# A change to a kernel

A Trainium2 kernel in Tile for eight cores. Each change is traced through the code before it is run; then its result is given, and at the end why.

## The inputs

From the reference program:

~~~python
kernel_name = 'mk_seq_preln_d1_jaxref_r4_4f9719'
~~~

The reference program's inputs, by name, type and shape, before any split over the cores:

~~~text
L0_attn_x: bfloat16 [8, 512, 256]
L0_attn_Wq: bfloat16 [256, 256]
L0_attn_bq: bfloat16 [256]
L0_attn_Wk: bfloat16 [256, 256]
L0_attn_bk: bfloat16 [256]
L0_attn_Wv: bfloat16 [256, 256]
L0_attn_bv: bfloat16 [256]
L0_attn_Wo: bfloat16 [256, 256]
L0_attn_bo: bfloat16 [256]
L0_ffn_gate_w: bfloat16 [16, 256]
L0_ffn_Wg: bfloat16 [16, 1024, 256]
L0_ffn_Wu: bfloat16 [16, 1024, 256]
L0_ffn_Wd: bfloat16 [16, 256, 1024]
L0_ffn_Sg: bfloat16 [512, 256]
L0_ffn_Su: bfloat16 [512, 256]
L0_ffn_Sd: bfloat16 [256, 512]
~~~

## The kernel

This version passes the check below.

~~~python
import numpy as np
import ml_dtypes
from concourse import mybir
import concourse.bass as bass
AF = mybir.ActivationFunctionType
ALU = mybir.AluOpType
AX = mybir.AxisListType
BF = mybir.dt.bfloat16
F32 = mybir.dt.float32
I32 = mybir.dt.int32
ALL = ("core_a", "core_b", "hbm")
RG = [list(range(8))]
NEG = -1.0e30
ROW = 144
T_SEARCH = 16
PASSES = 4
def input_shard_spec():
    return {
        "L0_attn_x": (ALL, None, None),
        "L0_ffn_Wg": (ALL, None, None),
        "L0_ffn_Wu": (ALL, None, None),
        "L0_ffn_Wd": (ALL, None, None),
    }
def _const_tables():
    p = np.arange(128)[:, None]
    cols, off = {"A": [], "B": [], "C": []}, {}
    def put(tb, name, a):
        off[name] = (tb, sum(c.shape[1] for c in cols[tb]), a.shape[1])
        cols[tb].append(a.astype(np.float32))
    put("A", "ident", (p == np.arange(128)[None]).astype(np.float32))
    put("A", "bm", (p // 16 == np.arange(8)[None]).astype(np.float32))
    put("A", "bm4", ((p % 64) // 16 == np.arange(4)[None]).astype(np.float32))
    put("A", "e0", np.repeat((p == 0), 16, 1).astype(np.float32))
    put("A", "ones", np.ones((128, 128)))
    c = np.arange(130)[None]
    r = p % 64
    band = np.where(c < 65, (c == 0) | (c - 1 >= r), (c == 65) | (c - 66 <= r))
    for name in ("mid", "0", "3"):
        hs = []
        for half in range(2):
            ok = band
            if name == "0":
                ok = ok & ~((c == 0) & ((half == 0) | (r == 0)))
                if half == 0:
                    ok = ok & ~((c > 0) & (c < 65))
            if name == "3" and half == 1:
                ok = ok & ~(c > 65)
            hs.append(np.where(ok, 0, NEG))
        put("B", "ms_" + name, np.concatenate(hs, 1))
    vb = np.zeros((128, 272))
    for i in range(16):
        vb[i, i * 17:(i + 1) * 17] = 1
    put("B", "vbm", vb)
    put("C", "tri", (p < np.arange(128)[None]).astype(np.float32))
    put("C", "pcol", p.astype(np.float32))
    put("C", "iv", np.repeat(np.arange(32), 64)[None].repeat(128, 0))
    put("C", "iu", np.repeat(np.arange(16), 64)[None].repeat(128, 0))
    put("C", "jj", np.tile(np.arange(32), 2)[None].repeat(128, 0))
    return {k: np.concatenate(v, 1).astype(ml_dtypes.bfloat16) for k, v in cols.items()}, off
def kernel(tc, ins, outs):
    nc = tc.nc
    V, S, G, PE = nc.vector, nc.scalar, nc.gpsimd, nc.tensor
    ET = mybir.EngineType
    x_in = ins["L0_attn_x"]
    out = outs[0]
    tabs, off = _const_tables()
    ctab = {k: nc.inline_tensor(v, name="ctab" + k) for k, v in tabs.items()}
    fio = np.zeros((128, 2 * T_SEARCH), np.float32)
    fio[:] = np.tile(np.arange(T_SEARCH), 2)[None]
    ftab = nc.inline_tensor(fio, name="ftab")
    em = np.zeros((8, 128, 2, 16), np.float32)
    for c in range(8):
        for e in range(2):
            em[c, :, e, 2 * c + e] = 1.0
    etab = nc.inline_tensor(em.reshape(8, 128, 32), name="etab")
    pid = nc.sync.partition_id()
    from contextlib import ExitStack
    with ExitStack() as st:
        sb = st.enter_context(tc.tile_pool(name="sb", bufs=1))
        wk = st.enter_context(tc.tile_pool(name="wk", bufs=2))
        ps = st.enter_context(tc.tile_pool(name="ps", bufs=1, space=bass.MemoryType.PSUM))
        dr = st.enter_context(tc.tile_pool(name="dr", bufs=1, space=bass.MemoryType.DRAM))
        def T(shape, dt, name):
            return sb.tile(shape, dt, name=name)
        def psS():
            return ps.tile([128, 2, 512], F32, name="psS", tag="S", bufs=3)
        psP = psS
        def psX(dt=F32):
            return ps.tile([128, 512 if dt == F32 else 1024], dt, name="psX", tag="mx", bufs=1)
        def psO(dt=F32):
            return ps.tile([128, 512 if dt == F32 else 1024], dt, name="psO", tag="O", bufs=1)
        def psM(dt=F32):
            flip[0] ^= 1
            return psX(dt) if flip[0] else psO(dt)
        flip = [0]
        S.preload_act_table_set("natural_log_exp_and_others")
        xt = T([128, 4, 256], BF, "xt")
        W = {n: T([128, 2, 256], BF, n) for n in ("Wq", "Wk", "Wv", "Wo")}
        cts = {k: T([128, v.shape[1]], BF, "ct" + k) for k, v in tabs.items()}
        bqc = T([128, 2], BF, "bqc")
        brow = T([1, 2, 256], BF, "brow")
        gw = T([16, 256], BF, "gw")
        ft = T([128, 2 * T_SEARCH], F32, "ft")
        emask = T([128, 2, 16], F32, "emask")
        def ldw(eng, n):
            eng.dma_start(out=W[n][:], in_=ins["L0_attn_" + n].rearrange("(k p) d -> p k d", p=128))
        nc.sync.dma_start(out=xt[:], in_=x_in[0].rearrange("(t p) d -> p t d", p=128))
        S.dma_start(out=cts["A"][:], in_=ctab["A"][:])
        ldw(nc.sync, "Wk")
        ldw(S, "Wq")
        nc.sync.dma_start(out=bqc[:], in_=ins["L0_attn_bq"][:].rearrange("(g p) -> p g", p=128))
        ldw(nc.sync, "Wv")
        S.dma_start(out=cts["B"][:], in_=ctab["B"][:])
        for i, n in enumerate(("bv", "bo")):
            nc.sync.dma_start(out=brow[:, i, :], in_=ins["L0_attn_" + n][:].unsqueeze(0))
        ldw(nc.sync, "Wo")
        nc.sync.dma_start(out=gw[:], in_=ins["L0_ffn_gate_w"][:])
        nc.sync.dma_start(out=ft[:], in_=ftab[:])
        nc.sync.dma_start(out=emask[:].rearrange("p a b -> p (a b)"), in_=etab[bass.ds(pid, 1)].rearrange("o p c -> (o p) c"))
        def C(name, rows=128):
            tb, o, n = off[name]
            return cts[tb][0:rows, o:o + n]
        ident, ones = C("ident"), C("ones")
        iof = ft[:, 0:2 * T_SEARCH]
        SgT = T([128, 2, 512], BF, "SgT")
        SuT = T([128, 2, 512], BF, "SuT")
        SdT = T([128, 4, 256], BF, "SdT")
        WgT = [T([128, 2, 1024], BF, f"WgT{e}") for e in range(2)]
        WuT = [T([128, 2, 1024], BF, f"WuT{e}") for e in range(2)]
        WdT = [T([128, 8, 256], BF, f"WdT{e}") for e in range(2)]
        ctr = dr.tile([8, 4, 128, 256], BF, name="ctr")
        ctr_flat = ctr[:].rearrange("r t p d -> (r t p d)").rearrange("(a p f) -> a p f", p=128, f=2048)
        zz = T([128, 2048], BF, "zz")
        late = [(SgT, ins["L0_ffn_Sg"][:]), (SuT, ins["L0_ffn_Su"][:]), (SdT, ins["L0_ffn_Sd"][:])]
        for e in range(2):
            late += [(WgT[e], ins["L0_ffn_Wg"][e]), (WuT[e], ins["L0_ffn_Wu"][e]), (WdT[e], ins["L0_ffn_Wd"][e])]
        def late_dma(n):
            for _ in range(n):
                if late:
                    a, b = late.pop(0)
                    nc.sync.dma_start_transpose(out=a[:], in_=b)
        def late_zero(a):
            nc.sync.dma_start(out=ctr_flat[a], in_=zz[:])
        KT = T([128, 2, 512], BF, "KT")
        KM = T([128, 2, 4, 640], BF, "KM")
        eps = T([128, 1], F32, "eps")
        Q016 = T([128, 48], BF, "Q016")
        Va = T([128, 4, 272], BF, "Va")
        Vs = T([128, 5, 272], BF, "Vs")
        VR = T([128, 2, 4, 16, 17], BF, "VR")
        cb = T([128, 6], F32, "cb")
        V.memset(eps[:], 1e-5)
        G.tensor_copy(cb[:, 2:6], C("bm4"))
        G.tensor_scalar(cb[:, 0:2], bqc[:], 0.25, None, op0=ALU.mult)
        G.memset(KM[:, :, :, 0:64], 0.0); G.memset(KM[:, :, :, 576:640], 0.0)
        G.memset(Q016[:], 0.0)
        G.memset(VR[:], 0.0)
        G.memset(zz[:], 0.0)
        G.memset(Va[:].rearrange("p t (h d) -> p t h d", d=17)[:, :, :, 16:17], 1.0)
        G.memset(Vs[0:64, 0, :], 0.0); G.memset(Vs[64:128, 4, :], 0.0)
        man = st.enter_context(ExitStack())
        man.enter_context(tc.manual_schedule(engines={ET.PE, ET.Activation, ET.DVE, ET.SP}))
        late_dma(6)
        wz = T([128, 512], BF, "wz")
        V.memset(wz[:], 0.0)
        pw_ = psX()
        for _ in range(12):
            PE.matmul(pw_[:], lhsT=wz[:, 0:128], rhs=wz[:], start=True, stop=True)
        def layernorm_stats(src, mv, t, pfx):
            s6 = wk.tile([128, 6], F32, name=pfx + "s6")
            V.bn_stats(s6[:], src)
            V.bn_aggr(mv[:, t, :], s6[:])
        def rstd_of(mv, rstd, sl):
            l = wk.tile([128, 4], F32, name="lnv")
            S.activation(l[:, sl], mv[:, sl, 1], AF.Ln, bias=eps[:])
            S.activation(rstd[:, sl], l[:, sl], AF.Exp, scale=-0.5)
        mv1, rs1 = T([128, 4, 2], F32, "mv1"), T([128, 4], F32, "rs1")
        xn = T([128, 4, 256], BF, "xn")
        for t in range(4):
            layernorm_stats(xt[:, t, :], mv1, t, "a")
            rstd_of(mv1, rs1, slice(t, t + 1))
        for t in range(4):
            V.tensor_scalar(xn[:, t, :], xt[:, t, :], mv1[:, t, 0:1], rs1[:, t:t + 1], op0=ALU.subtract, op1=ALU.mult)
        xnT = T([128, 2, 512], BF, "xnT")
        pt = psM(BF)
        for t in range(4):
            for k in range(2):
                PE.transpose(pt[:, k * 512 + t * 128:k * 512 + t * 128 + 128], xn[:, t, k * 128:(k + 1) * 128], ident)
        V.tensor_copy(xnT[:].rearrange("p k t -> p (k t)"), pt[:])
        QT = T([128, 2, 512], BF, "QT")
        orow = C("ones", 1)
        def qk(g):
            pq = psP()
            for which, n in enumerate(("Wk", "Wq")):
                for k in range(2):
                    PE.matmul(pq[:, which, :], lhsT=W[n][:, k, g * 128:(g + 1) * 128], rhs=xnT[:, k, :], start=(k == 0), stop=(k == 1))
            S.activation(KT[:, g, :], pq[:, 0, :], AF.Copy)
            S.activation(QT[:, g, :], pq[:, 1, :], AF.Identity, scale=0.25, bias=cb[:, g:g + 1])
        def kmask(g, r0):
            for r in range(r0, r0 + 2):
                V.tensor_scalar(KM[:, g, r, 64:576], KT[:, g, :], cb[:, 2 + r:3 + r], None, op0=ALU.mult)
        va4, vs4 = Va[:].rearrange("p t (h d) -> p t h d", d=17), Vs[:].rearrange("p t (h d) -> p t h d", d=17)
        def vproj(tp):
            pv = psP()
            for ti in range(2):
                t = 2 * tp + ti
                for k in range(2):
                    PE.matmul(pv[:, ti, 0:256], lhsT=xnT[:, k, t * 128:(t + 1) * 128], rhs=W["Wv"][:, k, :], start=(k == 0), stop=False)
                PE.matmul(pv[:, ti, 0:256], lhsT=orow, rhs=brow[:, 0, :], start=False, stop=True)
            S.activation(va4[:, 2 * tp:2 * tp + 2, :, 0:16], pv[:, :, 0:256].rearrange("p t (h d) -> p t h d", d=16), AF.Copy)
        def vshift():
            nc.sync.dma_start(out=Vs[0:64, 1:5, :], in_=Va[64:128, 0:4, :])
            nc.sync.dma_start(out=Vs[64:128, 0:4, :], in_=Va[0:64, 0:4, :])
            G.tensor_copy(VR[0:64, 1, 0:3, 0::2], va4[0:64, 1:4, 0::2])
            G.tensor_copy(VR[64:128, 0, 1:4, 1::2], va4[64:128, 0:3, 1::2])
            G.tensor_copy(VR[0:64, 0, :, 0::2], vs4[0:64, 1:5, 0::2])
            G.tensor_copy(VR[64:128, 1, :, 1::2], vs4[64:128, 0:4, 1::2])
        bm = C("bm")
        V0 = T([16, 272], BF, "V0")
        m0, l0, rl0 = T([16, 1], F32, "m0"), T([16, 1], F32, "l0"), T([16, 1], F32, "rl0")
        P0 = T([16, 512], BF, "P0")
        P0T = T([128, 64], BF, "P0T")
        T0 = T([16, 272], BF, "T0")
        row0 = T([1, 272], BF, "row0")
        gwT = T([128, 2, 16], BF, "gwT")
        sgw = T([128, 16], F32, "sgw")
        def pre_v0():
            pv0 = psX()
            PE.matmul(pv0[0:16, 0:272], lhsT=C("e0"), rhs=Va[:, 0], start=True, stop=True)
            V.tensor_tensor(V0[:], pv0[0:16, 0:272], C("vbm", 16), op=ALU.mult)
        def pre_a():
            V.tensor_tensor(Q016[:].rearrange("p (g x) -> p g x", x=24)[:, :, 0:8], QT[:, :, 0:1].to_broadcast([128, 2, 8]), bm.unsqueeze(1).to_broadcast([128, 2, 8]), op=ALU.mult)
        def pre_b():
            p = psX()
            for g in range(2):
                PE.matmul(p[0:16, :], lhsT=Q016[:, g * 16:(g + 1) * 16], rhs=KT[:, g, :], start=(g == 0), stop=(g == 1))
            V.tensor_reduce(m0[:], p[0:16, :], axis=AX.X, op=ALU.max, negate=True)
            S.activation(P0[:], p[0:16, :], AF.Exp, bias=m0[:], accum_out=l0[:])
            V.reciprocal(rl0[:], l0[:])
        def pre_c():
            p = psX(BF)
            for kb in range(4):
                PE.transpose(p[:, kb * 16:(kb + 1) * 16], P0[:, kb * 128:(kb + 1) * 128], ident[0:16, 0:16])
            V.tensor_copy(P0T[:], p[:, 0:64])
        def pre_d():
            p = psX()
            for kb in range(4):
                PE.matmul(p[0:16, 0:272], lhsT=P0T[:, kb * 16:(kb + 1) * 16], rhs=Va[:, kb], start=(kb == 0), stop=(kb == 3))
            V.scalar_tensor_tensor(T0[:], p[0:16, 0:272], rl0[:], C("vbm", 16), op0=ALU.mult, op1=ALU.mult)
        def pre_e():
            p = psX()
            PE.matmul(p[0:1, 0:272], lhsT=ones[0:16, 0:1], rhs=T0[:], start=True, stop=True)
            V.tensor_copy(row0[:], p[0:1, 0:272])
        def pre_gw():
            pgw = psX(BF)
            for k in range(2):
                PE.transpose(pgw[:, 16 * k:16 * k + 16], gw[:, k * 128:(k + 1) * 128], ident[0:16, 0:16])
            V.tensor_copy(gwT[:].rearrange("p k e -> p (k e)"), pgw[:, 0:32])
        def pre_sgw():
            p = psX()
            for k in range(2):
                PE.matmul(p[:, 0:16], lhsT=ones, rhs=gwT[:, k, :], start=(k == 0), stop=(k == 1))
            V.tensor_copy(sgw[:], p[:, 0:16])
        Sp, nms, sgs, ls, PTs, Os, pgTs = {}, {}, {}, {}, {}, {}, {}
        def s_chunk(c):
            b, q4 = c // 4, c % 4
            G8, j0 = q4 // 2, 2 * (q4 % 2)
            if q4 == 0:
                nms[b] = wk.tile([128, 16], F32, name="nm")
                sgs[b] = wk.tile([128, 16], F32, name="sg")
            mk = C("ms_0" if b == 0 else ("ms_3" if b == 3 else "ms_mid")).rearrange("p (h a c) -> p h a c", h=2, c=65)
            p = psS()
            Sp[c] = p
            for hf in range(2):
                for i in range(2):
                    PE.matmul(p[64 * hf:64 * hf + 64, i, :].rearrange("p (j a c) -> p j a c", j=2, c=128)[:, :, :, 0:65],
                              lhsT=ident[64 * i:64 * i + 64, 64 * i:64 * i + 64], rhs=mk[64 * i:64 * i + 64, hf].unsqueeze(1).to_broadcast([64, 2, 2, 65]),
                              start=True, stop=False, skip_group_check=True, tile_position=(64 * i, 64 * hf))
            for j in range(2):
                for hf in range(2):
                    for i in range(2):
                        k0 = 128 * b + 64 * hf
                        PE.matmul(p[64 * hf:64 * hf + 64, i, j * 256 + 1:j * 256 + 193],
                                  lhsT=QT[64 * i:64 * i + 64, G8, k0:k0 + 64], rhs=KM[64 * i:64 * i + 64, G8, j0 + j, k0:k0 + 192],
                                  start=False, stop=True, skip_group_check=True, tile_position=(64 * i, 64 * hf))
            for i in range(2):
                PE.matmul(p[:, i, 0:512:256], lhsT=QT[64 * i:64 * i + 64, G8, 128 * b:128 * b + 128], rhs=KM[64 * i:64 * i + 64, G8, j0:j0 + 2, 64],
                          start=False, stop=True, skip_group_check=True, tile_position=(64 * i, 0))
            nm, sg = [t[b][:, 8 * G8:8 * G8 + 8].rearrange("p (i x) -> p i x", x=4)[:, :, j0:j0 + 2] for t in (nms, sgs)]
            V.tensor_reduce(nm, p[:].rearrange("p i (j c) -> p i j c", c=256)[:, :, :, 0:193], axis=AX.X, op=ALU.max, negate=True)
            V.tensor_tensor(sg, p[:, :, 0:512:256], nm, op=ALU.add)
        def e_chunk(c):
            b, q4 = c // 4, c % 4
            P = wk.tile([128, 768], BF, name="P", bufs=3)
            for rr in range(4):
                i, j = rr // 2, rr % 2
                h = 8 * (q4 // 2) + 2 * (q4 % 2) + 4 * i + j
                S.activation(P[:, rr * 192:(rr + 1) * 192], Sp[c][:, i, j * 256 + 1:j * 256 + 193], AF.Exp, bias=nms[b][:, h:h + 1])
            PT = wk.tile([128, 6, 128], BF, name="PT", bufs=4)
            PTs[c] = PT
            if c < 14:
                nc.sync.dma_start_transpose(out=PT[:], in_=P[:])
            else:
                Pl[c] = P
            if q4 == 3:
                pgb = wk.tile([128, 16], BF, name="pgb")
                S.activation(pgb[:], sgs[b][:], AF.Exp)
                pgTs[b] = pgb
        def p_tr(c):
            p = ps.tile([128, 2, 1024], BF, name="psS", tag="S", bufs=3)
            for i in range(6):
                PE.transpose(p[:, i // 3, (i % 3) * 128:(i % 3 + 1) * 128], Pl[c][:, i * 128:(i + 1) * 128], ident)
            V.tensor_copy(PTs[c][:, 0:3, :].rearrange("p a q -> p (a q)"), p[:, 0, 0:384])
            if c == 14:
                V.tensor_copy(PTs[c][:, 3:6, :].rearrange("p a q -> p (a q)"), p[:, 1, 0:384])
            else:
                S.activation(PTs[c][:, 3:6, :].rearrange("p a q -> p (a q)"), p[:, 1, 0:384], AF.Copy)
        Pl = {}
        def pg_fin(b):
            p = psX(BF)
            PE.transpose(p[0:16, 0:128], pgTs[b][:], ident)
            t = wk.tile([16, 128], BF, name="pgT")
            V.tensor_copy(t[:], p[0:16, 0:128])
            pgTs[b] = t
        def pv_chunk(c):
            b, q4 = c // 4, c % 4
            PT = PTs[c]
            if q4 == 0:
                Os[b] = psO()
            O = Os[b]
            for pr in range(2):
                he = 8 * (q4 // 2) + 2 * (q4 % 2) + 4 * pr
                ho = he + 1
                ce, co = slice(he * 17, he * 17 + 17), slice(ho * 17, ho * 17 + 17)
                for hf in range(2):
                    vt = Vs[:, b] if hf == 0 else Va[:, b]
                    PE.matmul(O[64 * hf:64 * hf + 64, ce], lhsT=PT[:, 3 * pr, 64 * hf:64 * hf + 64], rhs=vt[:, ce], start=(q4 == 0 and pr == 0), stop=True, skip_group_check=True, tile_position=(0, 64 * hf))
                for hf in range(2):
                    vt = Va[:, b] if hf == 0 else Vs[:, b + 1]
                    PE.matmul(O[64 * hf:64 * hf + 64, co], lhsT=PT[:, 3 * pr + 2, 64 * hf:64 * hf + 64], rhs=vt[:, co], start=False, stop=True, skip_group_check=True, tile_position=(0, 64 * hf))
                for hf in range(2):
                    PE.matmul(O[64 * hf:64 * hf + 64, he * 17:he * 17 + 34], lhsT=PT[:, 3 * pr + 1, 64 * hf:64 * hf + 64], rhs=VR[:, hf, b, he:he + 2].rearrange("p h d -> p (h d)"), start=False, stop=True, skip_group_check=True, tile_position=(0, 64 * hf))
            if q4 == 3:
                PE.matmul(O[:, 0:272], lhsT=pgTs[b][:], rhs=V0[:], start=False, stop=True, skip_group_check=True)
        x1 = T([128, 4, 256], F32, "x1")
        mv2, rs2 = T([128, 4, 2], F32, "mv2"), T([128, 4], F32, "rs2")
        xr = T([128, 4, ROW], F32, "xr")
        xn2T = T([128, 2, 512], BF, "xn2T")
        sc = T([128, 4, 16], F32, "sc")
        scs = T([128, 8, 4, 2], F32, "scs")
        ons, ots, los = {}, {}, {}
        def tail0(b):
            On = wk.tile([128, 256], BF, name="On")
            O3 = Os[b][:, 0:272].rearrange("p (h d) -> p h d", d=17)
            rec = wk.tile([128, 16, 1], F32, name="rec")
            V.reciprocal(rec[:], O3[:, :, 16:17])
            V.tensor_tensor(On[:].rearrange("p (h d) -> p h d", d=16), O3[:, :, 0:16], rec[:].to_broadcast([128, 16, 16]), op=ALU.mult)
            if b == 0:
                V.tensor_copy(On[0:1, :].rearrange("p (h d) -> p h d", d=16), row0[:].rearrange("p (h d) -> p h d", d=17)[:, :, 0:16])
            ons[b] = On
        def tail1(b):
            pT = psX(BF)
            for k in range(2):
                PE.transpose(pT[:, k * 128:(k + 1) * 128], ons[b][:, k * 128:(k + 1) * 128], ident)
            OT = wk.tile([128, 2, 128], BF, name="OT")
            cp(b, OT[:].rearrange("p k q -> p (k q)"), pT[:, 0:256])
            ots[b] = OT
        def cp(b, o, i):
            if b < 2:
                V.tensor_copy(o, i)
            else:
                S.activation(o, i, AF.Copy)
        def tail2(b):
            pw = psX()
            PE.matmul(pw[:, 0:256], lhsT=orow, rhs=brow[:, 1, :], start=True, stop=False)
            for k in range(2):
                PE.matmul(pw[:, 0:256], lhsT=ots[b][:, k, :], rhs=W["Wo"][:, k, :], start=False, stop=(k == 1))
            V.tensor_tensor(x1[:, b, :], xt[:, b, :], pw[:, 0:256], op=ALU.add)
            xhi = wk.tile([128, 256], BF, name="xhi")
            xlo = wk.tile([128, 256], BF, name="xlo")
            (S.activation(xhi[:], x1[:, b, :], AF.Copy) if b >= 2 else G.tensor_copy(xhi[:], x1[:, b, :]))
            s6 = wk.tile([128, 6], F32, name="bs6")
            V.bn_stats(s6[:], x1[:, b, :])
            E = V if b >= 2 else G
            E.tensor_tensor(xlo[:], x1[:, b, :], xhi[:], op=ALU.subtract)
            V.bn_aggr(mv2[:, b, :], s6[:])
            rstd_of(mv2, rs2, slice(b, b + 1))
            los[b] = (xhi, xlo)
        def tail3(b):
            px = psX(BF)
            for i, t in enumerate(los[b]):
                for k in range(2):
                    PE.transpose(px[:, 256 * i + k * 128:256 * i + (k + 1) * 128], t[:, k * 128:(k + 1) * 128], ident)
            xT = wk.tile([128, 2, 2, 128], BF, name="xT")
            V.tensor_copy(xT[:].rearrange("p a k q -> p (a k q)"), px[:, 0:512])
            los[b] = xT
        def tail4(b):
            pl = psX()
            for a in range(2):
                for k in range(2):
                    PE.matmul(pl[:, 0:16], lhsT=los[b][:, a, k, :], rhs=gwT[:, k, :], start=(a == 0 and k == 0), stop=(a == 1 and k == 1))
            u = wk.tile([128, 16], F32, name="u")
            V.scalar_tensor_tensor(u[:], sgw[:], mv2[:, b, 0:1], pl[:, 0:16], op0=ALU.mult, op1=ALU.subtract)
            lm, nr = wk.tile([128, 1], F32, name="lm"), wk.tile([128, 1], F32, name="nr")
            V.tensor_scalar(nr[:], rs2[:, b:b + 1], -1.0, None, op0=ALU.mult)
            V.tensor_reduce(lm[:], u[:], axis=AX.X, op=ALU.min)
            V.tensor_tensor(lm[:], lm[:], rs2[:, b:b + 1], op=ALU.mult)
            ex = wk.tile([128, 16], F32, name="ex")
            es = wk.tile([128, 1], F32, name="es")
            S.activation(ex[:], u[:], AF.Exp, bias=lm[:], scale=nr[:], accum_out=es[:])
            er = wk.tile([128, 1], F32, name="er")
            V.reciprocal(er[:], es[:])
            V.tensor_scalar(scs[:, :, b, :], ex[:].rearrange("p (s e) -> p s e", e=2), er[:], None, op0=ALU.mult)
            G.tensor_scalar(xr[:, b, 128:144], ex[:], er[:], None, op0=ALU.mult)
        def tail5(b):
            E = V if b >= 2 else G
            E.tensor_scalar(xr[:, b, 0:128].bitcast(BF), x1[:, b, :], mv2[:, b, 0:1], rs2[:, b:b + 1], op0=ALU.subtract, op1=ALU.mult)
        def tail6(b):
            px = psX(BF)
            for k in range(2):
                PE.transpose(px[:, k * 128:(k + 1) * 128], xr[:, b, k * 64:(k + 1) * 64].bitcast(BF), ident)
            cp(b, xn2T[:, :, 128 * b:128 * b + 128], px[:, 0:256].rearrange("p (k q) -> p k q", q=128))
        PVL = 4
        sched = {}
        def at(step, f, *a):
            sched.setdefault(step, []).append((f, a))
        at(0, kmask, 0, 2)
        at(0, qk, 1)
        at(1, kmask, 1, 0)
        at(1, vproj, 0)
        at(1, vproj, 1)
        at(1, vshift)
        at(1, kmask, 1, 2)
        for i, f in enumerate((pre_a, pre_v0, pre_b, pre_c, pre_d, pre_e, pre_gw, pre_sgw)):
            at(max(2, i + 1), f)
        for i in range(3):
            at(4 + 3 * i, late_dma, 1)
        tl = (tail0, tail1, tail2, tail3, tail4, tail5, tail6)
        for b in range(3):
            at(4 * b + 6, pg_fin, b)
            for i, f in enumerate(tl):
                at(4 * b + 3 + PVL + i + (i > 3), f, b)
        drain = [(e_chunk, 15), (p_tr, 14), (pv_chunk, 12), "tail", (pv_chunk, 13), (pv_chunk, 14), (p_tr, 15), (pg_fin, 3), "tail", (pv_chunk, 15), (tail0, 3), "tail",
                 (tail1, 3), (tail2, 3), "tail", (tail3, 3), (tail4, 3), (tail5, 3), "tail", (tail6, 3), "tail", "tail", "tail"]
        qk(0)
        kmask(0, 0)
        for s in range(16):
            s_chunk(s)
            if 0 <= s - 1:
                e_chunk(s - 1)
            for f, a in sched.get(s, []):
                if not f.__name__.startswith("tail"):
                    f(*a)
            if 0 <= s - PVL:
                pv_chunk(s - PVL)
            for f, a in sched.get(s, []):
                if f.__name__.startswith("tail"):
                    f(*a)
        s = 15
        for d in drain:
            if d == "tail":
                s += 1
                for f, a in sched.get(s, []):
                    f(*a)
            else:
                d[0](d[1])
        nc.sync.dma_start(out=cts["C"][:], in_=ctab["C"][:])
        for i in range(4):
            late_zero(i)
        man.close()
        def xchg(o, i, sems_kind, pat, **kw):
            with tc.collective(replica_groups=RG, shared_outs=[o], sems=1) as cc:
                (recv,) = cc.sems
                inc = cc.remote_dma_broadcast_einops(o, i, remote_sem=recv, **{sems_kind: pat}, **kw)
                cc.wait_inc(recv, inc, acquire=[o])
        scr = T([128, 8, 8], F32, "scr")
        xchg(scr[:], scs[:].rearrange("p s t e -> p s (t e)"), "rearrange", "R p S k -> S p R k")
        xg = dr.tile([8, 4, 128, ROW], F32, name="xg")
        xchg(xg[:], xr[:], "repeat", "R p t d -> S R t p d")
        base = T([128, 4, 256], F32, "base")
        hs = T([128, 4, 512], BF, "hs")
        for m in range(4):
            p = psP()
            for k in range(2):
                PE.matmul(p[:, 0, :], lhsT=SgT[:, k, m * 128:(m + 1) * 128], rhs=xn2T[:, k, :], start=(k == 0), stop=(k == 1))
            for k in range(2):
                PE.matmul(p[:, 1, :], lhsT=SuT[:, k, m * 128:(m + 1) * 128], rhs=xn2T[:, k, :], start=(k == 0), stop=(k == 1))
            ga = wk.tile([128, 512], BF, name="ga")
            S.activation(ga[:], p[:, 0, :], AF.Gelu)
            V.tensor_tensor(hs[:, m, :], ga[:], p[:, 1, :], op=ALU.mult)
        for t in range(4):
            p = psM()
            for m in range(4):
                PE.matmul(p[:, 0:256], lhsT=hs[:, m, t * 128:(t + 1) * 128], rhs=SdT[:, m, :], start=(m == 0), stop=(m == 3))
            V.tensor_tensor(base[:, t, :], x1[:, t, :], p[:, 0:256], op=ALU.add)
        s2 = T([128, 2, 32], F32, "s2")
        V.tensor_copy(s2[:].rearrange("p e (r t) -> p e r t", t=4), scr[:].rearrange("p r (t e) -> p e r t", e=2))
        lo = T([128, 2, 1], F32, "lo")
        V.memset(lo[:], 0.0)
        Ts = T_SEARCH
        for ps_i in range(PASSES):
            step = float(Ts) ** -(ps_i + 1)
            thr = wk.tile([128, 2, Ts], F32, name="thr")
            V.scalar_tensor_tensor(thr[:], iof.rearrange("p (e k) -> p e k", e=2), step, lo[:].to_broadcast([128, 2, Ts]), op0=ALU.mult, op1=ALU.add)
            cmp = wk.tile([128, 32, 2, Ts], BF, name="cmp")
            V.tensor_tensor(cmp[:], s2[:].rearrange("p e j -> p j e").unsqueeze(3).to_broadcast([128, 32, 2, Ts]), thr[:].unsqueeze(1).to_broadcast([128, 32, 2, Ts]), op=ALU.is_ge)
            pc = psM()
            for j in range(32):
                PE.matmul(pc[:, 0:2 * Ts], lhsT=ones, rhs=cmp[:, j].rearrange("p e k -> p (e k)"), start=(j == 0), stop=(j == 31))
            ge = wk.tile([128, 2, Ts], F32, name="ge")
            V.tensor_scalar(ge[:], pc[:, 0:2 * Ts].rearrange("p (e k) -> p e k", e=2), 512.0, None, op0=ALU.is_ge)
            V.tensor_tensor(ge[:], ge[:], thr[:], op=ALU.mult)
            V.tensor_reduce(lo[:].rearrange("p e o -> p (e o)"), ge[:], axis=AX.X, op=ALU.max)
        mk = T([128, 2, 32], BF, "mk")
        V.tensor_tensor(mk[:], s2[:], lo[:].to_broadcast([128, 2, 32]), op=ALU.is_ge)
        pp = psM()
        mkf = mk[:].rearrange("p e j -> p (e j)")
        PE.matmul(pp[:, 0:64], lhsT=C("tri"), rhs=mkf, start=True, stop=True, skip_group_check=True)
        PE.matmul(pp[:, 64:128], lhsT=ones, rhs=mkf, start=True, stop=True, skip_group_check=True)
        cnt = T([128, 2, 32], F32, "cnt")
        V.tensor_copy(cnt[:].rearrange("p e j -> p (e j)"), pp[:, 64:128])
        inc = T([128, 2, 32], F32, "inc")
        for e in range(2):
            V.tensor_tensor_scan(inc[:, e, :], cnt[:, e, :], cnt[:, e, :], 0.0, op0=ALU.add, op1=ALU.bypass)
        V.tensor_tensor(inc[:], inc[:], cnt[:], op=ALU.subtract)
        pos = T([128, 64], F32, "pos")
        V.tensor_tensor(pos[:], inc[:].rearrange("p e j -> p (e j)"), pp[:, 0:64], op=ALU.add)
        big = T([128, 64], F32, "big")
        V.tensor_scalar(big[:], mkf, -4096.0, 4096.0, op0=ALU.mult, op1=ALU.add)
        V.tensor_tensor(pos[:], pos[:], big[:], op=ALU.add)
        posi = T([128, 64], I32, "posi")
        V.tensor_copy(posi[:], pos[:])
        vi, ui = T([128, 64], I32, "vi"), T([128, 64], I32, "ui")
        V.tensor_scalar(vi[:], posi[:], 31, None, op0=ALU.bitwise_and)
        V.tensor_scalar(ui[:], posi[:], 5, None, op0=ALU.logical_shift_right)
        vb, ub = T([128, 64], BF, "vb"), T([128, 64], BF, "ub")
        V.tensor_copy(vb[:], vi[:])
        V.tensor_copy(ub[:], ui[:])
        V1 = T([128, 32, 64], BF, "V1")
        V.tensor_tensor(V1[:], vb[:].unsqueeze(1).to_broadcast([128, 32, 64]), C("iv").rearrange("p (v j) -> p v j", j=64), op=ALU.is_equal)
        U1 = T([128, 2, 16, 64], BF, "U1")
        V.tensor_tensor(U1[:, 0], ub[:].unsqueeze(1).to_broadcast([128, 16, 64]), C("iu").rearrange("p (v j) -> p v j", j=64), op=ALU.is_equal)
        U2 = T([128, 16, 64], BF, "U2")
        V.tensor_tensor(U1[:, 1], U1[:, 0], C("jj").unsqueeze(1).to_broadcast([128, 16, 64]), op=ALU.mult)
        pcf = T([128, 1], F32, "pcf")
        V.tensor_copy(pcf[:], C("pcol"))
        V.tensor_scalar(U1[:, 0], U1[:, 0], pcf[:], None, op0=ALU.mult)
        pid_ps = psM()
        for e in range(2):
            for j in range(32):
                for u in range(4):
                    ej = e * 32 + j
                    PE.matmul(pid_ps[32 * u:32 * u + 32, 8 * e:8 * e + 8].rearrange("p (w h) -> p w h", w=2),
                              lhsT=V1[:, :, ej], rhs=U1[:, :, u::4, ej],
                              start=(j == 0 and e == 0), stop=(j == 31), tile_position=(0, 32 * u), skip_group_check=True)
        idxf = T([128, 2, 4], F32, "idxf")
        idx = T([128, 2, 4], I32, "idx")
        pq2 = pid_ps[:, 0:16].rearrange("p (e w h) -> p e w h", e=2, w=2)
        V.tensor_copy(idxf[:], pq2[:, :, 0, :])
        V.scalar_tensor_tensor(idx[:], pq2[:, :, 1, :], 128.0, idxf[:], op0=ALU.mult, op1=ALU.add)
        xgf = xg[:].rearrange("r t p d -> (r t p) d")
        ctf = ctr[:].rearrange("r t p d -> (r t p) d")
        xe = [T([128, 4, ROW], F32, f"xe{e}") for e in range(2)]
        for e in range(2):
            for h in range(4):
                G.indirect_dma_start(out=xe[e][:, h, :], out_offset=None, in_=xgf, in_offset=bass.IndirectOffsetOnAxis(ap=idx[:, e, h:h + 1], axis=0))
        for e in range(2):
            wsl = T([128, 4, 16], F32, f"wsl{e}")
            w = T([128, 4], F32, f"w{e}")
            V.tensor_tensor(wsl[:], xe[e][:, :, 128:144], emask[:, e:e + 1, :].to_broadcast([128, 4, 16]), op=ALU.mult)
            V.tensor_reduce(w[:], wsl[:], axis=AX.X, op=ALU.add)
            xeT = T([128, 2, 512], BF, f"xeT{e}")
            pt = psM(BF)
            for h in range(4):
                for k in range(2):
                    PE.transpose(pt[:, k * 512 + h * 128:k * 512 + h * 128 + 128], xe[e][:, h, k * 64:(k + 1) * 64].bitcast(BF), ident)
            V.tensor_copy(xeT[:].rearrange("p k t -> p (k t)"), pt[:])
            hT = T([128, 8, 512], BF, f"hT{e}")
            for m in range(8):
                p = psP()
                for k in range(2):
                    PE.matmul(p[:, 0, :], lhsT=WgT[e][:, k, m * 128:(m + 1) * 128], rhs=xeT[:, k, :], start=(k == 0), stop=(k == 1))
                for k in range(2):
                    PE.matmul(p[:, 1, :], lhsT=WuT[e][:, k, m * 128:(m + 1) * 128], rhs=xeT[:, k, :], start=(k == 0), stop=(k == 1))
                ga = wk.tile([128, 512], BF, name="ga")
                S.activation(ga[:], p[:, 0, :], AF.Gelu)
                V.tensor_tensor(hT[:, m, :], ga[:], p[:, 1, :], op=ALU.mult)
            for h in range(4):
                p = psM()
                for m in range(8):
                    PE.matmul(p[:, 0:256], lhsT=hT[:, m, h * 128:(h + 1) * 128], rhs=WdT[e][:, m, :], start=(m == 0), stop=(m == 7))
                eo = wk.tile([128, 256], BF, name="eo", bufs=4)
                V.tensor_scalar(eo[:], p[:, 0:256], w[:, h:h + 1], None, op0=ALU.mult)
                G.indirect_dma_start(out=ctf, out_offset=bass.IndirectOffsetOnAxis(ap=idx[:, e, h:h + 1], axis=0), in_=eo[:], in_offset=None,
                                     **(dict(compute_op=ALU.add, oob_is_err=True) if e == 1 else {}))
        cr = T([128, 8, 4, 256], BF, "cr")
        fin = T([128, 4, 256], BF, "fin")
        fo = T([128, 8, 4, 256], BF, "fo")
        xchg(cr[:], ctr[:], "rearrange", "R S t p d -> S p R t d")
        for tp in range(2):
            p = psP()
            for r in range(8):
                PE.matmul(p[:, 0, :], lhsT=ident, rhs=cr[:, r, 2 * tp:2 * tp + 2, :].rearrange("p t d -> p (t d)"), start=(r == 0), stop=(r == 7))
            V.tensor_tensor(fin[:, 2 * tp:2 * tp + 2, :], base[:, 2 * tp:2 * tp + 2, :], p[:, 0, :].rearrange("p (t d) -> p t d", d=256), op=ALU.add)
        xchg(fo[:], fin[:], "repeat", "R p t d -> S p R t d")
        nc.sync.dma_start(out=out[:].rearrange("b (t p) d -> p b t d", p=128), in_=fo[:])
~~~

## The check

Each version is built for the chip and then run in the instruction-level simulator with its race detector on. The run must end, and the outputs must be finite and agree with the reference within bounds. A version can fail by a data race, a semaphore race, a deadlock, NaN or inf, wrong values, a read of memory that it has not written, or a refusal by the build. The simulator fills memory that was never written with NaN and refuses most reads of bytes that still belong to an earlier tile. Tile gives a tile its slot at its first write; tiles of one tag take their slots in the order in which the code first writes them, while other ready work may be reordered; a deadlock over slots is found when the kernel is built.

## Change 1, to the kernel above

~~~diff
--- before.py
+++ after.py
@@ -439,31 +439,29 @@
         for b in range(3):
             at(4 * b + 6, pg_fin, b)
             for i, f in enumerate(tl):
-                at(4 * b + 3 + PVL + i + (i > 3), f, b)
-        drain = [(e_chunk, 15), (p_tr, 14), (pv_chunk, 12), "tail", (pv_chunk, 13), (pv_chunk, 14), (p_tr, 15), (pg_fin, 3), "tail", (pv_chunk, 15), (tail0, 3), "tail",
-                 (tail1, 3), (tail2, 3), "tail", (tail3, 3), (tail4, 3), (tail5, 3), "tail", (tail6, 3), "tail", "tail", "tail"]
+                at(4 * b + 3 + PVL + i + (i > 3 and b == 0), f, b)
+        drain = [(e_chunk, 15), (tail5, 1), (tail1, 2), (tail6, 1), (p_tr, 14), (pv_chunk, 12), (tail2, 2), (p_tr, 15), (pv_chunk, 13), (tail3, 2), (pv_chunk, 14), (pg_fin, 3),
+                 (tail4, 2), (pv_chunk, 15), (tail0, 3), (tail1, 3), (tail2, 3), (tail5, 2), (tail3, 3), (tail4, 3), (tail6, 2), (tail5, 3), (tail6, 3)]
         qk(0)
         kmask(0, 0)
         for s in range(16):
+            todo = [x for x in sched.get(s, []) if not (x[0].__name__.startswith("tail") and x[1][0] == 2 and x[0] is not tail0)]
+            old = [x for x in todo if x[0] in (tail4, tail5, tail6)]
+            new_ = [x for x in todo if x[0] in (tail0, tail1, tail2, tail3)]
+            for f, a in old:
+                f(*a)
             s_chunk(s)
             if 0 <= s - 1:
                 e_chunk(s - 1)
-            for f, a in sched.get(s, []):
-                if not f.__name__.startswith("tail"):
+            for f, a in todo:
+                if (f, a) not in old and (f, a) not in new_:
                     f(*a)
             if 0 <= s - PVL:
                 pv_chunk(s - PVL)
-            for f, a in sched.get(s, []):
-                if f.__name__.startswith("tail"):
-                    f(*a)
-        s = 15
-        for d in drain:
-            if d == "tail":
-                s += 1
-                for f, a in sched.get(s, []):
-                    f(*a)
-            else:
-                d[0](d[1])
+            for f, a in new_:
+                f(*a)
+        for f, a in drain:
+            f(a)
         nc.sync.dma_start(out=cts["C"][:], in_=ctab["C"][:])
         for i in range(4):
             late_zero(i)
~~~

### Trace

1. Hunks, in diff order.
 - The `at(...)` line for tails: the extra step `(i > 3)` now applies only for `b == 0`, which changes the step keys of tail4, tail5 and tail6 for b=1 and b=2.
 - `drain` becomes a flat list of (function, argument) pairs, with the tails of b=1, 2 and 3 spelled out.
 - The loop over `s` builds `todo`, `old` (tail4 to tail6) and `new_` (tail0 to tail3). `old` runs before `s_chunk(s)`, `new_` after `pv_chunk`.
 - The post-loop walk over `"tail"` markers is removed, and `for f, a in drain: f(a)` replaces it.
 - No shape, pool, buffer count, engine or operand changes. Tags whose order moves: `mx`, `O`, `S` (PSUM) and `On`, `rec`, `OT`, `xhi`, `xlo`, `bs6`, `lnv`, `xT`, `u`…`er`, `PT`, `pgT` (SBUF).

2. Does every tail run exactly once? The key is 4b+7+i, plus 1 for i>3 when b=0.
 - b=0: tail0..3 at 7, 8, 9, 10 and tail4..6 at 12, 13, 14, all inside `range(16)`.
 - b=1: tail0..4 at 11..15; tail5 at 16 and tail6 at 17 are never reached by the loop. The drain holds `(tail5, 1)` and `(tail6, 1)`.
 - b=2: tail0 at 15. The `todo` filter drops the other tails of b=2, none of which has a key below 16 anyway. The drain has tail1, 2, 3, 4, 5, 6 with argument 2.
 - b=3: the drain has tail0 through tail6 with argument 3.
 - Total 28, no omission or duplicate. So x1, xr, scs and xn2T are filled for all four blocks.

3. Python mechanics. `x[1][0] == 2` would fail on `pre_a`, whose argument tuple is empty. It sits behind `x[0].__name__.startswith("tail") and`, so the short circuit protects it. `(f, a) not in old` compares functions and tuples of ints. `kmask`, `qk`, `vproj`, `vshift`, `pre_*`, `late_dma` and `pg_fin` are in neither list and run in the middle as before. `f(a)` in the drain passes an int, which every listed function takes.

4. Non-tail pieces at the end. The loop's last trip, s=15, runs `s_chunk(15)`, `e_chunk(14)`, `pv_chunk(11)`. The drain supplies e_chunk 15, p_tr 14 and 15, pv_chunk 12 to 15, pg_fin 3. `Pl[14]` is set at s=15 and `Pl[15]` by the drain's first entry, before their p_tr. `pgTs[3]` is made by e_chunk(15), turned by pg_fin(3), then read in pv_chunk(15); the order in the list agrees.

5. Are the dictionary and data producers ahead of their consumers?
 - s=7: row0 comes from pre_e at step 6; tail0(0) runs after pv_chunk(3), which finished Os[0].
 - s=11: pv_chunk(7) then tail0(1). s=12: tail1(1); s=13: tail2(1); s=14: tail3(1); s=15: tail4(1), which reads los[1] as the xT that tail3 stored.
 - s=12: tail4(0) moves before s_chunk(12), but tail3(0) was at 10, and `gwT` and `sgw` were written at steps 7 and 8.
 - Drain, b=1: tail5 writes xr, then tail6 reads it.
 - Drain, b=2: tail1, tail2, tail3, tail4, tail5, tail6. b=3: pv_chunk(15), tail0, tail1, tail2, tail3, tail4, tail5, tail6.
 Each read follows its write in program order, so Tile records the dependency and emits the semaphores, on the unscheduled GpSimd queue included.

6. Could the manual order on PE, Activation, DVE and SP put a new tile's first write ahead of an old tile's last access, so that a queue waits on itself?
 - `O`, bufs=1: Os[1] is first written by pv_chunk(4) at s=8, after tail0(0) at s=7. Os[2] by pv_chunk(8) at s=12, after tail0(1) at s=11. Os[3] by pv_chunk(12) in the drain, after tail0(2) at s=15. Closed by `for f, a in new_` running within the same step.
 - `mx`, bufs=1: pg_fin, the pre_* pieces, tail1, 2, 3, 4 and 6 each allocate, write and evacuate inside one call; none leaves a psX tile open across calls.
 - `S`, bufs=3: p_tr(14) takes the slot of Sp[13], last read by e_chunk(13) at s=14; p_tr(15) that of Sp[14], read at s=15; the first psP after `man.close()` that of Sp[15], read by the drain's first entry.

7. The same test for SBUF rotation.
 - `PT`, bufs=4: PT[14] is first written in p_tr(14) and needs pv_chunk(10), s=14. PT[15] in p_tr(15) needs pv_chunk(11), s=15. In the middle, e_chunk(8) at s=9 needs pv_chunk(4) at s=8.
 - `P`, bufs=3: e_chunk(15) reuses P[12], whose reader is the DMA transpose queued at s=13.
 - `On`: On[3] needs tail1(1), s=12. `OT`: OT[3] needs tail2(1), s=13. `xhi`/`xlo`: the b=3 tiles need tail3(1), s=14. `xT`: xT[3] in tail3(3) needs tail4(1), s=15; xT[2] needs tail4(0), s=12.
 - `u`, `lm`, `nr`, `ex`, `es`, `er`: used only inside one tail4, GpSimd's read of `ex` and `er` included.
 - `pgb`: b=3 needs pg_fin(1), s=10. `pgT`: b=3 needs pv_chunk(7), s=11.
 - `nm`/`sg`: unchanged order.
 Every old last access precedes the new first write, so no cycle arises.

8. New neighbours on TensorE. Does tail4(0), directly before s_chunk(12), bring two row tiles into one bank? The Trainium skill warns that TensorE writes from different row tiles into one bank must not overlap. tail4 writes the `mx` bank, s_chunk the `S` pair, where `p[..., i, ...]` keeps row tile 64*i in bank i. In the drain, tail6(1) and tail2(2) use `mx`, p_tr uses `S`, pv_chunk uses `O`. Banks are distinct.

9. PSUM accumulation groups. Do interleaved drain entries clear another group's bits? The Trainium skill says `first_mm` clears the whole 2 KiB bank on the quadrants written. O's group for b=3 spans pv_chunk 12 to 15 with tail2(2), p_tr(15), tail3(2), pg_fin(3) and tail4(2) in between, yet those start only in `mx` or `S` banks. The bits of `O` survive.

10. Removed lines: the old marker loop carried no explicit wait. Cross-core exchanges, `late_zero` and the `cts["C"]` load still follow the drain. DMA transposes all stay on `nc.sync`, so no second crossbar stream appears.

11. Weighing. The change is a pure reordering with every piece present once. The riskiest access is pv_chunk(12) taking the single `O` slot early in the drain; tail0(2) at s=15, kept by `x[0] is not tail0`, closes it. The forecast is a pass, with a little doubt left for how the build places the GpSimd work of tail5(1).

Verdict before the run: it passes the check (chance of passing: 92 in 100).

### Result

The version passed the check.

## Why change 1 passed

A near version read memory that it had not written, or went out of bounds:

~~~text
concourse.bass_interp.WorkerFailure: Worker process crashed during simulation: 1 (exit code 1), 2 (exit code 1), 3 (exit code 1), 4 (exit code 1), 5 (exit code 1), 6 (exit code 1), 7 (exit code 1), 8 (exit code 1)
Worker 1 raised RuntimeError: Attempt to read data for sbuf tensor xn2T_244 (id: 65) accessed memory that's partially uninitialized
(The other workers' errors are in this exception's `raised`, and on stderr.)
~~~

From that version to this one:

~~~diff
--- before.py
+++ after.py
@@ -440,6 +440,6 @@
             at(4 * b + 6, pg_fin, b)
             for i, f in enumerate(tl):
-                at(4 * b + 3 + PVL + i + (i > 3), f, b)
-        drain = [(e_chunk, 15), (tail1, 2), (p_tr, 14), (pv_chunk, 12), (tail2, 2), (p_tr, 15), (pv_chunk, 13), (tail3, 2), (pv_chunk, 14), (pg_fin, 3),
+                at(4 * b + 3 + PVL + i + (i > 3 and b == 0), f, b)
+        drain = [(e_chunk, 15), (tail5, 1), (tail1, 2), (tail6, 1), (p_tr, 14), (pv_chunk, 12), (tail2, 2), (p_tr, 15), (pv_chunk, 13), (tail3, 2), (pv_chunk, 14), (pg_fin, 3),
                  (tail4, 2), (pv_chunk, 15), (tail0, 3), (tail1, 3), (tail2, 3), (tail5, 2), (tail3, 3), (tail4, 3), (tail6, 2), (tail5, 3), (tail6, 3)]
         qk(0)
~~~

The easiest place to break is coverage: after the edit a tail runs only if its step key lies in `range(16)` or its pair stands in `drain`. The old loop over `"tail"` markers had picked up keys of 16 and above.

In the near version the added `(i > 3)` applied to every b. So tail4, tail5 and tail6 of b=1 had keys 16, 17 and 18, and its `drain` names none of them. tail6(1) is what writes `xn2T[:, :, 128 * b:128 * b + 128]`, columns 128 to 255. The shared expert's matmuls read `rhs=xn2T[:, k, :]`, all 512 columns. Nothing else in the kernel reads xn2T, so that read is the one behind "xn2T_244 ... partially uninitialized". The same omission left block 1 of `scs` and `xr` unwritten.

Here `(i > 3 and b == 0)` puts tail4(1) at key 15, inside the loop. `(tail5, 1)` and `(tail6, 1)` in the drain write xr and then columns 128 to 255. In the kernel before the change, the marker loop ran them.

Order holds as well: the drain has tail5(1) before tail6(1), and tail0(2) at s=15 reads the single `O` slot before pv_chunk(12) takes it. The rule, from the code and the message: every slice of a tile must be written before a matmul reads the whole as its `rhs`.

The trace in hindsight. The forecast was right. Step 2 decided it: the count of 28 calls, with tail4(1) at key 15 and tail5(1), tail6(1) in the drain, is the very thing the near version lacked. One detail in step 6 is false: "the pre_* pieces" that "each allocate" a psX tile include `pre_a`, which contains no psX; the conclusion about `mx` stands. Step 7 leaves out `rec`, `bs6` and `lnv`, listed in step 1; each tail's tiles of those tags are used inside the one call (with `rstd_of`), so nothing is open there. Step 11 ranks the `O` slot as the riskiest access, while the near run failed on coverage, already closed in step 2. The pass settles the doubt about tail5(1) on GpSimd for the build and the simulator; the chip was not run.

To carry over. When a loop that picked up leftover scheduled calls is replaced by a hand-written list, compute each call's step key and check that every call whose key falls past the loop is in the list, in producer-before-consumer order.
